# GpSimd start-up writes and low-rank operand splitting, with the first-batch wait conditions, in the four-layer fp32r kernel

A Trainium2 kernel in raw Bass, reviewed for correctness before it was run.

## The reference

~~~python
import numpy as np
import jax
import jax.numpy as jnp
def _softmax(x, axis=-1):
    return jax.nn.softmax(x, axis=axis)
def _gelu(x):
    return jax.nn.gelu(x, approximate=True)
def _silu(x):
    return jax.nn.silu(x)
def _sigmoid(x):
    return jax.nn.sigmoid(x)
def _layernorm(x, axis=-1, eps=1e-05):
    m = jnp.mean(x, axis=axis, keepdims=True)
    v = jnp.var(x, axis=axis, keepdims=True)
    return (x - m) / jnp.sqrt(v + eps)
def _scatter_add(tgt, idx, src, axis=0):
    return tgt.at[idx].add(src)
def _segment_sum(src, seg, n):
    return jax.ops.segment_sum(src, seg, n)
kernel_name = 'mk_cond_resid_d4_seqx_r8_f88727'
def setup_inputs(seed: int=0):
    np.random.seed(seed)
    _w = jnp.asarray
    def _rec_inputs():
        import jax
        import jax.numpy as jnp
        _rk = jax.random.key(seed)
        x = -0.000125 + 0.9999 * jax.random.normal(jax.random.fold_in(_rk, 1), (8, 128, 512), jnp.float32)
        _lenS = 128 - jax.random.randint(jax.random.fold_in(_rk, 7), (8,), 0, max(1, 128 // 4) + 1, jnp.int32)
        _lenS2 = 128 - jax.random.randint(jax.random.fold_in(_rk, 8), (8,), 0, max(1, 128 // 4) + 1, jnp.int32)
        itok_B_6_15 = jax.random.randint(jax.random.fold_in(_rk, 11), (8,), 6, 16, jnp.int32)
        itok_B_0_15 = jax.random.randint(jax.random.fold_in(_rk, 12), (8,), 0, 16, jnp.int32)
        itok_B_9_3973 = jax.random.randint(jax.random.fold_in(_rk, 13), (8,), 9, 3974, jnp.int32)
        itok_B_1_7 = jax.random.randint(jax.random.fold_in(_rk, 14), (8,), 1, 8, jnp.int32)
        return (x, itok_B_6_15, itok_B_0_15, itok_B_9_3973, itok_B_1_7)
    x, itok_B_6_15, itok_B_0_15, itok_B_9_3973, itok_B_1_7 = _rec_inputs()
    def _L0_cond_setup():
        import jax, jax.numpy as jnp
        import numpy as np
        B, S, D_IN, D_OUT = (4, 256, 512, 512)
        RANK, MAX_LORAS = (16, 32)
        key = jax.random.key(seed)
        ks = jax.random.split(key, 6)
        x = jax.random.normal(ks[0], (B, S, D_IN), dtype=jnp.float32)
        adapter_ids = jax.random.randint(ks[1], (B,), 0, MAX_LORAS)
        base_weight = jax.random.normal(ks[2], (D_OUT, D_IN), dtype=jnp.float32) * D_IN ** (-0.5)
        base_bias = jax.random.normal(ks[3], (D_OUT,), dtype=jnp.float32) * 0.01
        lora_A_w = jax.random.normal(ks[4], (MAX_LORAS, RANK, D_IN), dtype=jnp.float32) * D_IN ** (-0.5)
        lora_B_w = jax.random.normal(ks[5], (MAX_LORAS, D_OUT, RANK), dtype=jnp.float32) * RANK ** (-0.5)
        return {'x': x, 'adapter_ids': adapter_ids, 'base_weight': base_weight, 'base_bias': base_bias, 'lora_A_w': lora_A_w, 'lora_B_w': lora_B_w}
    _L0_cond_all = _L0_cond_setup()
    _L0_cond_in = {k: v for k, v in _L0_cond_all.items() if k in ('base_weight', 'base_bias', 'lora_A_w', 'lora_B_w')}
    del _L0_cond_all
    def _L1_cond_setup():
        import jax, jax.numpy as jnp
        import numpy as np
        MAX_LORAS = 16
        IN, OUT = (512, 512)
        B, S = (8, 256)
        key = jax.random.key(seed)
        k1, k2, k3 = jax.random.split(key, 3)
        x = jax.random.normal(k1, (B, S, IN), dtype=jnp.float32)
        adapter_ids = jax.random.randint(k2, (B,), 0, MAX_LORAS)
        weight = jax.random.normal(k3, (MAX_LORAS, OUT, IN), dtype=jnp.float32) * 0.02
        return {'x': x, 'adapter_ids': adapter_ids, 'weight': weight}
    _L1_cond_all = _L1_cond_setup()
    _L1_cond_in = {k: v for k, v in _L1_cond_all.items() if k in ('weight',)}
    del _L1_cond_all
    def _L2_cond_setup():
        import jax, jax.numpy as jnp
        import numpy as np
        from jax import lax
        B, E, T = (32, 64, 512)
        K = 5
        PAD = (K - 1) // 2
        key = jax.random.key(seed)
        k1, k2, k3 = jax.random.split(key, 3)
        x = jax.random.normal(k1, (B, E, T), dtype=jnp.float32)
        length = jax.random.randint(k2, (B,), 1, T + 1, dtype=jnp.int64)
        conv_w = jax.random.normal(k3, (1, 1, K), dtype=jnp.float32) * (1.0 / np.sqrt(K))
        return {'x': x, 'length': length, 'conv_w': conv_w}
    _L2_cond_all = _L2_cond_setup()
    _L2_cond_in = {k: v for k, v in _L2_cond_all.items() if k in ('conv_w',)}
    del _L2_cond_all
    def _L3_cond_setup():
        import jax, jax.numpy as jnp
        import numpy as np
        B, S, D_IN, D_OUT = (4, 256, 512, 512)
        N_ADAPTERS, MAX_RANK = (8, 16)
        key = jax.random.key(seed)
        ks = jax.random.split(key, 7)
        x = jax.random.normal(ks[0], (B, S, D_IN), dtype=jnp.float32)
        weight = jax.random.normal(ks[1], (D_OUT, D_IN), dtype=jnp.float32) * (1.0 / np.sqrt(D_IN))
        bias = jax.random.normal(ks[2], (D_OUT,), dtype=jnp.float32) * 0.01
        lora_a_weights = jax.random.normal(ks[3], (N_ADAPTERS, MAX_RANK, D_IN), dtype=jnp.float32) * (1.0 / np.sqrt(D_IN))
        lora_b_weights = jax.random.normal(ks[4], (N_ADAPTERS, D_OUT, MAX_RANK), dtype=jnp.float32) * 0.02
        scaling_factors = jax.random.uniform(ks[5], (N_ADAPTERS,), dtype=jnp.float32, minval=0.5, maxval=2.0)
        adapter_id = jax.random.randint(ks[6], (B,), 0, N_ADAPTERS, dtype=jnp.int64)
        return {'x': x, 'weight': weight, 'bias': bias, 'lora_a_weights': lora_a_weights, 'lora_b_weights': lora_b_weights, 'scaling_factors': scaling_factors, 'adapter_id': adapter_id}
    _L3_cond_all = _L3_cond_setup()
    _L3_cond_in = {k: v for k, v in _L3_cond_all.items() if k in ('weight', 'bias', 'lora_a_weights', 'lora_b_weights', 'scaling_factors')}
    del _L3_cond_all
    return {'x': x, 'itok_B_6_15': itok_B_6_15, 'itok_B_0_15': itok_B_0_15, 'itok_B_9_3973': itok_B_9_3973, 'itok_B_1_7': itok_B_1_7, 'L0_cond_base_weight': _L0_cond_in['base_weight'], 'L0_cond_base_bias': _L0_cond_in['base_bias'], 'L0_cond_lora_A_w': _L0_cond_in['lora_A_w'], 'L0_cond_lora_B_w': _L0_cond_in['lora_B_w'], 'L1_cond_weight': _L1_cond_in['weight'], 'L2_cond_conv_w': _L2_cond_in['conv_w'], 'L3_cond_weight': _L3_cond_in['weight'], 'L3_cond_bias': _L3_cond_in['bias'], 'L3_cond_lora_a_weights': _L3_cond_in['lora_a_weights'], 'L3_cond_lora_b_weights': _L3_cond_in['lora_b_weights'], 'L3_cond_scaling_factors': _L3_cond_in['scaling_factors']}
def reference(x, itok_B_6_15, itok_B_0_15, itok_B_9_3973, itok_B_1_7, L0_cond_base_weight, L0_cond_base_bias, L0_cond_lora_A_w, L0_cond_lora_B_w, L1_cond_weight, L2_cond_conv_w, L3_cond_weight, L3_cond_bias, L3_cond_lora_a_weights, L3_cond_lora_b_weights, L3_cond_scaling_factors):
    import jax
    import jax.numpy as jnp
    def _L0_cond_ref(x, adapter_ids, base_weight, base_bias, lora_A_w, lora_B_w):
        import jax, jax.numpy as jnp
        import numpy as np
        B, S, D_IN, D_OUT = (4, 256, 512, 512)
        RANK, MAX_LORAS = (16, 32)
        result = jnp.einsum('bsd,od->bso', x, base_weight) + base_bias
        A = lora_A_w[adapter_ids]
        Bw = lora_B_w[adapter_ids]
        h = jnp.einsum('bsd,brd->bsr', x, A)
        lora_out = jnp.einsum('bsr,bor->bso', h, Bw)
        result = result + lora_out
        return result.astype(x.dtype)
    def _L1_cond_ref(x, adapter_ids, weight):
        import jax, jax.numpy as jnp
        import numpy as np
        MAX_LORAS = 16
        IN, OUT = (512, 512)
        B, S = (8, 256)
        w = weight[adapter_ids]
        return jnp.einsum('bsi,boi->bso', x, w)
    def _L2_cond_ref(x, length, conv_w):
        import jax, jax.numpy as jnp
        import numpy as np
        from jax import lax
        B, E, T = (32, 64, 512)
        K = 5
        PAD = (K - 1) // 2
        mask = (jnp.arange(T)[None, :] < length[:, None]).astype(x.dtype)
        denom = length.astype(x.dtype)[:, None]
        y = jnp.einsum('bet,bt->be', x, mask) / denom
        yc = lax.conv_general_dilated(y[:, None, :], conv_w, window_strides=(1,), padding=[(PAD, PAD)], dimension_numbers=('NCH', 'OIH', 'NCH'))[:, 0, :]
        gate = jax.nn.sigmoid(yc)
        return x * gate[:, :, None]
    def _L3_cond_ref(x, weight, bias, lora_a_weights, lora_b_weights, scaling_factors, adapter_id):
        import jax, jax.numpy as jnp
        import numpy as np
        B, S, D_IN, D_OUT = (4, 256, 512, 512)
        N_ADAPTERS, MAX_RANK = (8, 16)
        base = jnp.einsum('bsi,oi->bso', x, weight) + bias
        a_sel = lora_a_weights[adapter_id]
        b_sel = lora_b_weights[adapter_id]
        scale = scaling_factors[adapter_id]
        low = jnp.einsum('bsi,bri->bsr', x, a_sel)
        delta = jnp.einsum('bsr,bor->bso', low, b_sel)
        return base + scale[:, None, None] * delta
    x = x + _L0_cond_ref(x, itok_B_6_15, L0_cond_base_weight, L0_cond_base_bias, L0_cond_lora_A_w, L0_cond_lora_B_w)
    x = x + _L1_cond_ref(x, itok_B_0_15, L1_cond_weight)
    x = x + _L2_cond_ref(x, itok_B_9_3973, L2_cond_conv_w)
    x = x + _L3_cond_ref(x, L3_cond_weight, L3_cond_bias, L3_cond_lora_a_weights, L3_cond_lora_b_weights, L3_cond_scaling_factors, itok_B_1_7)
    return x
_drawn_inputs = setup_inputs
def setup_inputs(seed=0):
    import zlib
    import numpy as np
    out = dict(_drawn_inputs(seed))
    spreads = {}
    factors = {'L0_cond_base_bias': 8.0,
     'L2_cond_conv_w': 4.502,
     'L3_cond_bias': 24.372,
     'L3_cond_scaling_factors': 3.035}
    for name, (base, spread) in spreads.items():
        noise = np.random.default_rng([zlib.crc32(name.encode()), seed]).standard_normal(out[name].shape)
        drawn = base * np.exp(spread * noise) if base else spread * noise
        out[name] = jnp.asarray(drawn.astype(out[name].dtype))
    for name, factor in factors.items():
        out[name] = (out[name] * factor).astype(out[name].dtype)
    return out
~~~

## The kernel before

This version failed with a data race:

~~~text
RaceCondition: Serialization hazard (Pool instruction with Q7 core 6 writing SBUF partitions 96-111 then Pool instruction with Q7 core 0 writing SBUF partitions 96-111): the earlier instruction is Pool instruction #9 and engine Pool is only synchronized with Pool instructions through #7 when the current instruction issues; two Q7 cores both reading, or both writing, the same 16 SBUF partitions at the same time can corrupt data and hang the Pool engine (seen on trn2 hardware). Make the Pool engine wait for the earlier instruction's completion before it issues the current one.
Earlier instruction:
I-393 :  PL TensorScalarAffineSelect out=[dt.float32@identity_halo_set:[[132, 128], [1, 132]]] in=[R[Pool_val_1065353216_394], dt.float32@identity_halo_set:[[132, 128], [1, 132]]] base=2 pattern=[[-1, 132]] channel_multiplier=1 compare_op=AluOpType.not_equal fill_value=nan  update:S[identity_ready]++1
Current instruction:
I-396 :  PL Memset out=[dt.float32@h0_cat_set+12288:[[128, 32], [1, 128]]] mode=Const constant=0  update:S[h0_static]++1
~~~

~~~python
from contextlib import ExitStack
import concourse.bass as bass
from concourse import mybir
from concourse.alu_op_type import AluOpType as ALU
ACT = mybir.ActivationFunctionType
F32 = mybir.dt.float32
F32R = mybir.dt.float32r
I32 = mybir.dt.int32
P = 128
B, S, D = 8, 128, 512
C = D // P
R = 16
TAPS = 5
HALO = (TAPS - 1) // 2
G = 32
LOW = 3 * G
DMA = 16
class Batch:
    def __init__(self, index, rounds, slot):
        self.index, self.rounds, self.slot = index, rounds, slot
    def shift(self, by):
        moved = self.slot + by
        return Batch(self.index + by, self.rounds + moved // 2, moved % 2)
def fixed(n):
    return Batch(n, n // 2, n % 2)
def layers_kernel(nc, xT, len_dram, id0, id1, id3, w0T, bias0, a0T, b0T, w1T, conv_w, w3T, bias3, a3T, b3T, scales, out):
    ctx = ExitStack()
    with ctx:
        def sb(name, shape, dt=F32):
            return ctx.enter_context(nc.sbuf_tensor(name, shape, dt))
        def psum(name):
            return ctx.enter_context(nc.psum_tensor(name, [P, D], F32))
        def sem(name):
            return ctx.enter_context(nc.semaphore(name))
        def sems(name, n):
            return [sem(f"{name}_{k}") for k in range(n)]
        x_raw = sb("x_raw", [P, 2, D])
        w0_raw = sb("w0_raw", [P, C, D])
        w1_raw = sb("w1_raw", [P, 2, C * D])
        w3_raw = sb("w3_raw", [P, C, D])
        a_raw = [sb(f"a{n}_raw", [P, 2, C, R]) for n in (0, 3)]
        b_raw = [sb(f"b{n}_raw", [P, 2, D]) for n in (0, 3)]
        scale = sb("scale", [P, 2])
        xT_hi, xT_lo = sb("xT_hi", [P, 2, D], F32R), sb("xT_lo", [P, 2, D], F32R)
        x1T_hi, x1T_lo = sb("x1T_hi", [P, D], F32R), sb("x1T_lo", [P, D], F32R)
        x2T_hi, x2T_lo = sb("x2T_hi", [P, D], F32R), sb("x2T_lo", [P, D], F32R)
        w0_hi, w0_lo = sb("w0_hi", [P, C, D], F32R), sb("w0_lo", [P, C, D], F32R)
        w1_hi, w1_lo = sb("w1_hi", [P, 2, C * D], F32R), sb("w1_lo", [P, 2, C * D], F32R)
        w3_hi, w3_lo = sb("w3_hi", [P, C, D], F32R), sb("w3_lo", [P, C, D], F32R)
        a_cat = [sb(f"a{n}_cat", [P, 2, C, 3, 2, R], F32R) for n in (0, 3)]
        b_cat = [sb(f"b{n}_cat", [P, 2, D], F32R) for n in (0, 3)]
        h_cat = [sb(f"h{n}_cat", [P, S], F32R) for n in (0, 3)]
        x1 = sb("x1", [P, 2, D])
        x2 = sb("x2", [P, D])
        masked = sb("masked", [P, D])
        x4 = sb("x4", [P, 2, D])
        identity_halo = sb("identity_halo", [P, P + 2 * HALO])
        identity = identity_halo[:, HALO:HALO + P]
        position = sb("position", [P, D])
        conv_taps = sb("conv_taps", [P, TAPS])
        band = sb("band", [P, P])
        bias3_rows = sb("bias3_rows", [P, D])
        bias0_raw = sb("bias0_raw", [P, D])
        bias0_hi = sb("bias0_hi", [P, D], F32R)
        bias0_lo = sb("bias0_lo", [P, D])
        length_int = sb("length_int", [P, B], I32)
        length = sb("length", [P, B])
        inv_length = sb("inv_length", [P, B])
        row_sum = sb("row_sum", [P, 1])
        gate = sb("gate", [P, 1])
        gate_plus_1 = sb("gate_plus_1", [P, 1])
        ps_l0, ps_l1, ps_l3 = psum("ps_l0"), psum("ps_l1"), psum("ps_l3")
        ps_x1T, ps_x2T = psum("ps_x1T"), psum("ps_x2T")
        ps_low = [psum("ps_low0"), psum("ps_low3")]
        ps_conv = psum("ps_conv")
        x_loaded, w1_loaded = sems("x_loaded", 2), sems("w1_loaded", 2)
        ab_loaded = [sems("ab0_loaded", 2), sems("ab3_loaded", 2)]
        w0_loaded, w3_loaded = sems("w0_loaded", C), sem("w3_loaded")
        bias0_loaded, small_loaded, bias3_loaded = sem("bias0_loaded"), sem("small_loaded"), sem("bias3_loaded")
        stored = sems("stored", 2)
        identity_zeroed, identity_ready, position_ready = sem("identity_zeroed"), sem("identity_ready"), sem("position_ready")
        h0_static, b_zeroed = sem("h0_static"), sem("b_zeroed")
        bias0_step, bias0_ready = sem("bias0_step"), sem("bias0_ready")
        length_ready, inv_length_ready = sem("length_ready"), sem("inv_length_ready")
        band_step, w0_plus_i, w3_plus_i = sem("band_step"), sem("w0_plus_i"), sem("w3_plus_i")
        w0_hi_ready, w0_split, w3_hi_ready, w3_split = sem("w0_hi_ready"), sem("w0_split"), sem("w3_hi_ready"), sem("w3_split")
        xT_hi_ready, xT_split = sem("xT_hi_ready"), sem("xT_split")
        w1_hi_ready, w1_split = sem("w1_hi_ready"), sem("w1_split")
        a_hi_ready, b_hi_ready = [sem("a0_hi_ready"), sem("a3_hi_ready")], [sem("b0_hi_ready"), sem("b3_hi_ready")]
        ab_split = [sem("ab0_split"), sem("ab3_split")]
        low_done = [sem("low0_done"), sem("low3_done")]
        h_hi_ready, h_split = [sem("h0_hi_ready"), sem("h3_hi_ready")], [sem("h0_split"), sem("h3_split")]
        l0_done, l1_done, l3_done = sem("l0_done"), sem("l1_done"), sem("l3_done")
        x1_ready, x2_ready = sem("x1_ready"), sem("x2_ready")
        x1T_done, x1T_hi_ready, x1T_split = sem("x1T_done"), sem("x1T_hi_ready"), sem("x1T_split")
        x2T_done, x2T_hi_ready, x2T_split = sem("x2T_done"), sem("x2T_hi_ready"), sem("x2T_split")
        row_sum_ready, conv_done, gate_ready, gate_plus_ready = sem("row_sum_ready"), sem("conv_done"), sem("gate_ready"), sem("gate_plus_ready")
        x4_ready = sem("x4_ready")
        AB_LOADS = [4, 5]
        W1_HALVES = [slice(k * C * D // 2, (k + 1) * C * D // 2) for k in range(2)]
        block = ctx.enter_context(nc.Block())
        @block.sync
        def _(sp):
            def load_x(b):
                if b.rounds is not 0:
                    sp.wait_ge(xT_split, b.index - 1)
                sp.dma_start(x_raw[:, b.slot, :], xT[bass.ds(b.index, 1), :, :].rearrange("b p n -> (b p) n")).then_inc(x_loaded[b.slot], DMA)
            def load_w1(b):
                which = sp.value_load(id1[0:1, bass.ds(b.index, 1)], min_val=0, max_val=w1T.shape[0] - 1)
                if b.rounds is not 0:
                    sp.wait_ge(w1_split, 2 * (b.index - 1))
                sp.dma_start(w1_raw[:, b.slot, :], w1T[bass.ds(which, 1), :, :].rearrange("b p n -> (b p) n")).then_inc(w1_loaded[b.slot], DMA)
            def load_ab(b, n):
                ids, a_dram, b_dram = ((id0, a0T, b0T), (id3, a3T, b3T))[n]
                which = sp.value_load(ids[0:1, bass.ds(b.index, 1)], min_val=0, max_val=a_dram.shape[0] - 1)
                if b.rounds is not 0:
                    sp.wait_ge(ab_split[n], 2 * (b.index - 1))
                    if n == 1:
                        sp.wait_ge(h_split[1], b.index - 1)
                else:
                    sp.wait_ge(b_zeroed, n + 1)
                landed = ab_loaded[n][b.slot]
                sp.dma_start(a_raw[n][:, b.slot, :, :].rearrange("p c r -> p (c r)"),
                             a_dram[bass.ds(which, 1), :, :].rearrange("b p n -> (b p) n")).then_inc(landed, DMA)
                for g in range(3):
                    sp.dma_start(b_raw[n][g * G:(g + 1) * G, b.slot, :],
                                 b_dram[bass.ds(which, 1), :, :].rearrange("b r n -> (b r) n")).then_inc(landed, DMA)
                if n == 1:
                    sp.dma_start(scale[:, b.slot:b.slot + 1], scales[0:1, bass.ds(which, 1)].partition_broadcast(P)).then_inc(landed, DMA)
            load_x(fixed(0))
            for c in range(C):
                sp.dma_start(w0_raw[:, c, :], w0T[:, c * D:(c + 1) * D]).then_inc(w0_loaded[c], DMA)
            load_ab(fixed(0), 0)
            load_w1(fixed(0))
            sp.dma_start(bias0_raw[LOW:LOW + 1, :], bias0).then_inc(bias0_loaded, DMA)
            sp.dma_start(bias0_raw[LOW + 1:LOW + 2, :], bias0).then_inc(bias0_loaded, DMA)
            sp.dma_start(length_int[:, :], len_dram.partition_broadcast(P)).then_inc(small_loaded, DMA)
            sp.dma_start(conv_taps[:, :], conv_w.partition_broadcast(P)).then_inc(small_loaded, DMA)
            load_x(fixed(1))
            load_ab(fixed(1), 0)
            load_w1(fixed(1))
            sp.dma_start(w3_raw[:, :, :].rearrange("p c n -> p (c n)"), w3T).then_inc(w3_loaded, DMA)
            sp.dma_start(bias3_rows[:, :], bias3.partition_broadcast(P)).then_inc(bias3_loaded, DMA)
            load_ab(fixed(0), 1)
            load_ab(fixed(1), 1)
            with sp.Fori(1, B // 2) as j:
                for slot in range(2):
                    b = Batch(2 * j + slot, j, slot)
                    load_x(b)
                    load_ab(b, 0)
                    load_w1(b)
                    load_ab(b, 1)
        @block.gpsimd
        def _(pool):
            for n in range(2):
                nc.gpsimd.memset(b_raw[n][:, :, :], 0.0).then_inc(b_zeroed, 1)
            nc.gpsimd.memset(identity_halo[:, :], 0.0).then_inc(identity_zeroed, 1)
            pool.wait_ge(identity_zeroed, 1)
            nc.gpsimd.affine_select(out=identity_halo[:, :], in_=identity_halo[:, :], compare_op=ALU.not_equal, fill=1.0,
                                    base=HALO, pattern=[[-1, P + 2 * HALO]], channel_multiplier=1).then_inc(identity_ready, 1)
            nc.gpsimd.memset(h_cat[0][LOW:P, :].bitcast(F32), 0.0).then_inc(h0_static, 1)
            pool.wait_ge(h0_static, 1)
            nc.gpsimd.memset(h_cat[0][LOW:LOW + 2, :].bitcast(F32), 1.0).then_inc(h0_static, 1)
            nc.gpsimd.iota(position[:, :], pattern=[[1, D]], base=0, channel_multiplier=0,
                           allow_small_or_imprecise_dtypes=True).then_inc(position_ready, 1)
            def split_ab(b, n):
                a_in = a_raw[n][:, b.slot, :, :].unsqueeze(2).broadcast_to([P, C, 3, R])
                a_hi, a_lo = a_cat[n][:, b.slot, :, :, 0, :], a_cat[n][:, b.slot, :, :, 1, :]
                b_in, b_out = b_raw[n][0:LOW, b.slot, :], b_cat[n][0:LOW, b.slot, :]
                pool.wait_ge(ab_loaded[n][b.slot], DMA * AB_LOADS[n] * (b.rounds + 1))
                if b.rounds is not 0:
                    pool.wait_ge((l0_done, l3_done)[n], b.index - 1)
                nc.gpsimd.tensor_copy(a_hi, a_in).then_inc(a_hi_ready[n], 1)
                nc.gpsimd.tensor_copy(b_out, b_in).then_inc(b_hi_ready[n], 1)
                pool.wait_ge(a_hi_ready[n], b.index + 1)
                nc.gpsimd.tensor_tensor(a_lo, a_in, a_hi.bitcast(F32), ALU.subtract).then_inc(ab_split[n], 1)
                pool.wait_ge(b_hi_ready[n], b.index + 1)
                nc.gpsimd.tensor_tensor(b_out[G:2 * G, :], b_in[G:2 * G, :], b_out[G:2 * G, :].bitcast(F32),
                                        ALU.subtract).then_inc(ab_split[n], 1)
            split_ab(fixed(0), 0)
            split_ab(fixed(1), 0)
            split_ab(fixed(0), 1)
            split_ab(fixed(1), 1)
            with pool.Fori(1, B // 2) as j:
                for slot in range(2):
                    for n in range(2):
                        split_ab(Batch(2 * j + slot, j, slot), n)
        @block.scalar
        def _(act):
            def x_hi(b):
                act.wait_ge(x_loaded[b.slot], DMA * (b.rounds + 1))
                if b.rounds is not 0:
                    act.wait_ge(l0_done, b.index - 1)
                nc.scalar.copy(xT_hi[:, b.slot, :], x_raw[:, b.slot, :]).then_inc(xT_hi_ready, 1)
            def w1_hi_half(b, half):
                if half == 0:
                    act.wait_ge(w1_loaded[b.slot], DMA * (b.rounds + 1))
                    if b.rounds is not 0:
                        act.wait_ge(l1_done, b.index - 1)
                cols = W1_HALVES[half]
                nc.scalar.copy(w1_hi[:, b.slot, cols], w1_raw[:, b.slot, cols]).then_inc(w1_hi_ready, 1)
            def h0_hi(b):
                act.wait_ge(low_done[0], b.index + 1)
                nc.scalar.copy(h_cat[0][0:LOW, :], ps_low[0][0:LOW, 0:S]).then_inc(h_hi_ready[0], 1)
            def h3_hi(b):
                act.wait_ge(low_done[1], b.index + 1)
                act.wait_ge(ab_loaded[1][b.slot], DMA * AB_LOADS[1] * (b.rounds + 1))
                nc.scalar.activation(h_cat[1][0:LOW, :], ps_low[1][0:LOW, 0:S], ACT.Copy,
                                     scale=scale[0:LOW, b.slot:b.slot + 1]).then_inc(h_hi_ready[1], 1)
            def copy_x1(b):
                act.wait_ge(l0_done, b.index + 1)
                if b.rounds is not 0:
                    act.wait_ge(x2_ready, b.index - 1)
                nc.scalar.copy(x1[:, b.slot, :], ps_l0[:, :]).then_inc(x1_ready, 1)
            def x1T_hi_part(b):
                act.wait_ge(x1T_done, b.index + 1)
                if b.index is not 0:
                    act.wait_ge(l1_done, b.index)
                nc.scalar.copy(x1T_hi[:, :], ps_x1T[:, :]).then_inc(x1T_hi_ready, 1)
            def x2T_hi_part(b):
                act.wait_ge(x2T_done, b.index + 1)
                if b.index is not 0:
                    act.wait_ge(l3_done, b.index)
                nc.scalar.copy(x2T_hi[:, :], ps_x2T[:, :]).then_inc(x2T_hi_ready, 1)
            def gate_rows(b):
                act.wait_ge(conv_done, b.index + 1)
                if b.index is 0:
                    act.wait_ge(inv_length_ready, 1)
                else:
                    act.wait_ge(gate_plus_ready, b.index)
                nc.scalar.activation(gate[:, :], ps_conv[:, 0:1], ACT.Sigmoid,
                                     scale=inv_length[:, bass.ds(b.index, 1)]).then_inc(gate_ready, 1)
            def store(b):
                act.wait_ge(x4_ready, b.index + 1)
                act.dma_start(out[bass.ds(b.index, 1), :, :].rearrange("b s n -> (b s) n"), x4[:, b.slot, :]).then_inc(stored[b.slot], DMA)
            x_hi(fixed(0))
            for c in range(C):
                act.wait_ge(w0_plus_i, c + 1)
                nc.scalar.copy(w0_hi[:, c, :], w0_raw[:, c, :]).then_inc(w0_hi_ready, 1)
            h0_hi(fixed(0))
            w1_hi_half(fixed(0), 0)
            copy_x1(fixed(0))
            w1_hi_half(fixed(0), 1)
            x1T_hi_part(fixed(0))
            x_hi(fixed(1))
            w1_hi_half(fixed(1), 0)
            w1_hi_half(fixed(1), 1)
            for c in range(C):
                act.wait_ge(w3_plus_i, c + 1)
                nc.scalar.copy(w3_hi[:, c, :], w3_raw[:, c, :]).then_inc(w3_hi_ready, 1)
            def step(b, last=False):
                before, after = b.shift(-1), b.shift(1)
                h0_hi(b)
                x2T_hi_part(before)
                copy_x1(b)
                gate_rows(before)
                h3_hi(before)
                if not last:
                    w1_hi_half(after, 0)
                x1T_hi_part(b)
                if not last:
                    x_hi(after)
                    w1_hi_half(after, 1)
                store(before)
            with act.Fori(0, B // 2 - 1) as j:
                for half in range(2):
                    step(Batch(2 * j, j, 0).shift(1 + half))
            step(fixed(B - 1), last=True)
            x2T_hi_part(fixed(B - 1))
            gate_rows(fixed(B - 1))
            h3_hi(fixed(B - 1))
            store(fixed(B - 1))
            for slot in range(2):
                act.wait_ge(stored[slot], DMA * (B // 2))
        @block.vector
        def _(dve):
            def subtract(out_, full, hi):
                return nc.vector.tensor_tensor(out_, full, hi.bitcast(F32), ALU.subtract)
            def x_lo(b):
                dve.wait_ge(xT_hi_ready, b.index + 1)
                subtract(xT_lo[:, b.slot, :], x_raw[:, b.slot, :], xT_hi[:, b.slot, :]).then_inc(xT_split, 1)
            def w1_lo_half(b, half):
                cols = W1_HALVES[half]
                dve.wait_ge(w1_hi_ready, 2 * b.index + half + 1)
                subtract(w1_lo[:, b.slot, cols], w1_raw[:, b.slot, cols], w1_hi[:, b.slot, cols]).then_inc(w1_split, 1)
            def h0_lo(b):
                dve.wait_ge(h_hi_ready[0], b.index + 1)
                subtract(h_cat[0][2 * G:LOW, :], ps_low[0][2 * G:LOW, 0:S], h_cat[0][2 * G:LOW, :]).then_inc(h_split[0], 1)
            def h3_lo(b):
                dve.wait_ge(h_hi_ready[1], b.index + 1)
                nc.vector.scalar_tensor_tensor(out=h_cat[1][2 * G:LOW, :], in0=ps_low[1][2 * G:LOW, 0:S],
                                               scalar=scale[2 * G:LOW, b.slot:b.slot + 1], in1=h_cat[1][2 * G:LOW, :].bitcast(F32),
                                               op0=ALU.mult, op1=ALU.subtract).then_inc(h_split[1], 1)
            def x1T_lo_part(b):
                dve.wait_ge(x1T_hi_ready, b.index + 1)
                subtract(x1T_lo[:, :], ps_x1T[:, :], x1T_hi[:, :]).then_inc(x1T_split, 1)
            def x2T_lo_part(b):
                dve.wait_ge(x2T_hi_ready, b.index + 1)
                subtract(x2T_lo[:, :], ps_x2T[:, :], x2T_hi[:, :]).then_inc(x2T_split, 1)
            def sum_x2(b):
                dve.wait_ge(l1_done, b.index + 1)
                if b.index is not 0:
                    dve.wait_ge(x2T_done, b.index)
                    dve.wait_ge(row_sum_ready, b.index)
                nc.vector.tensor_tensor(x2[:, :], ps_l1[:, :], x1[:, b.slot, :], ALU.add).then_inc(x2_ready, 1)
                dve.wait_ge(x2_ready, b.index + 1)
                if b.index is not 0:
                    dve.wait_ge(conv_done, b.index)
                nc.vector.scalar_tensor_tensor(out=masked[:, :], in0=position[:, :], scalar=length[:, bass.ds(b.index, 1)], in1=x2[:, :],
                                               op0=ALU.is_lt, op1=ALU.mult, accum_out=row_sum[:, :]).then_inc(row_sum_ready, 1)
            def add_1_to_gate(b):
                dve.wait_ge(gate_ready, b.index + 1)
                if b.index is not 0:
                    dve.wait_ge(x4_ready, b.index)
                nc.vector.tensor_scalar(gate_plus_1[:, :], gate[:, :], 1.0, None, ALU.add).then_inc(gate_plus_ready, 1)
            def result(b):
                dve.wait_ge(l3_done, b.index + 1)
                dve.wait_ge(gate_plus_ready, b.index + 1)
                if b.rounds is not 0:
                    dve.wait_ge(stored[b.slot], DMA * b.rounds)
                nc.vector.scalar_tensor_tensor(out=x4[:, b.slot, :], in0=ps_l3[:, :], scalar=gate_plus_1[:, 0:1], in1=bias3_rows[:, :],
                                               op0=ALU.mult, op1=ALU.add).then_inc(x4_ready, 1)
            def add_identity(w_raw, done):
                for c in range(C):
                    if done is w0_plus_i:
                        dve.wait_ge(w0_loaded[c], DMA)
                    diagonal = w_raw[:, c, c * P:(c + 1) * P]
                    nc.vector.tensor_tensor(diagonal, diagonal, identity, ALU.add).then_inc(done, 1)
                    yield c
            x_lo(fixed(0))
            dve.wait_ge(identity_ready, 1)
            def w_lo(c, w_lo_, w_raw, w_hi_, hi_ready, split):
                dve.wait_ge(hi_ready, c + 1)
                subtract(w_lo_[:, c, :], w_raw[:, c, :], w_hi_[:, c, :]).then_inc(split, 1)
            for c in add_identity(w0_raw, w0_plus_i):
                if c:
                    w_lo(c - 1, w0_lo, w0_raw, w0_hi, w0_hi_ready, w0_split)
            w_lo(C - 1, w0_lo, w0_raw, w0_hi, w0_hi_ready, w0_split)
            rows = slice(LOW, LOW + 2)
            dve.wait_ge(bias0_loaded, 2 * DMA)
            nc.vector.tensor_copy(bias0_hi[rows, :], bias0_raw[rows, :]).then_inc(bias0_step, 1)
            dve.wait_ge(bias0_step, 1)
            subtract(bias0_lo[rows, :], bias0_raw[rows, :], bias0_hi[rows, :]).then_inc(bias0_step, 1)
            dve.wait_ge(bias0_step, 2)
            nc.vector.tensor_scalar(bias0_lo[rows, :], bias0_lo[rows, :], identity[rows, LOW + 1:LOW + 2], None, ALU.mult).then_inc(bias0_step, 1)
            for slot in range(2):
                nc.vector.memset(b_cat[0][LOW:P, slot, :].bitcast(F32), 0.0).then_inc(bias0_step, 1)
            dve.wait_ge(bias0_step, 5)
            for slot in range(2):
                nc.vector.scalar_tensor_tensor(out=b_cat[0][rows, slot, :], in0=bias0_hi[rows, :].bitcast(F32), scalar=identity[rows, LOW:LOW + 1],
                                               in1=bias0_lo[rows, :], op0=ALU.mult, op1=ALU.add).then_inc(bias0_ready, 1)
            h0_lo(fixed(0))
            w1_lo_half(fixed(0), 0)
            w1_lo_half(fixed(0), 1)
            x1T_lo_part(fixed(0))
            x_lo(fixed(1))
            dve.wait_ge(small_loaded, 2 * DMA)
            nc.vector.tensor_copy(length[:, :], length_int[:, :]).then_inc(length_ready, 1)
            dve.wait_ge(length_ready, 1)
            nc.vector.reciprocal(inv_length[:, :], length[:, :]).then_inc(inv_length_ready, 1)
            dve.wait_ge(position_ready, 1)
            sum_x2(fixed(0))
            w1_lo_half(fixed(1), 0)
            w1_lo_half(fixed(1), 1)
            for t in range(TAPS):
                ones_at = identity_halo[:, t:t + P]
                if t == 0:
                    nc.vector.tensor_scalar(band[:, :], ones_at, conv_taps[:, 0:1], None, ALU.mult).then_inc(band_step, 1)
                else:
                    dve.wait_ge(band_step, t)
                    nc.vector.scalar_tensor_tensor(out=band[:, :], in0=ones_at, scalar=conv_taps[:, t:t + 1], in1=band[:, :],
                                                   op0=ALU.mult, op1=ALU.add).then_inc(band_step, 1)
            dve.wait_ge(w3_loaded, DMA)
            for c in add_identity(w3_raw, w3_plus_i):
                pass
            for c in range(C):
                w_lo(c, w3_lo, w3_raw, w3_hi, w3_hi_ready, w3_split)
            dve.wait_ge(bias3_loaded, DMA)
            def step(b, last=False):
                before, after = b.shift(-1), b.shift(1)
                h0_lo(b)
                x2T_lo_part(before)
                h3_lo(before)
                if not last:
                    w1_lo_half(after, 0)
                x1T_lo_part(b)
                if not last:
                    x_lo(after)
                add_1_to_gate(before)
                result(before)
                if not last:
                    w1_lo_half(after, 1)
                sum_x2(b)
            with dve.Fori(0, B // 2 - 1) as j:
                for half in range(2):
                    step(Batch(2 * j, j, 0).shift(1 + half))
            step(fixed(B - 1), last=True)
            x2T_lo_part(fixed(B - 1))
            h3_lo(fixed(B - 1))
            add_1_to_gate(fixed(B - 1))
            result(fixed(B - 1))
        @block.tensor
        def _(pe):
            def low_rank(b, n, hi, lo):
                pe.wait_ge(ab_split[n], 2 * (b.index + 1))
                for c in range(C):
                    a = a_cat[n][:, b.slot, c, :, :, :].rearrange("p g k r -> p (g k r)")
                    for k, part in enumerate((hi, lo)):
                        last = nc.tensor.matmul(ps_low[n][0:LOW, 0:S], a, part[:, c * P:(c + 1) * P],
                                                start=(c == 0 and k == 0), stop=(c == C - 1 and k == 1))
                last.then_inc(low_done[n], 1)
            def product(ps, chunks, hi, lo, w_hi_, w_lo_, last_stops=False):
                for c in chunks:
                    rows, cols = slice(c * P, (c + 1) * P), slice(c * D, (c + 1) * D)
                    nc.tensor.matmul(ps[:, :], hi[:, rows], w_hi_[:, cols], start=(c == 0), stop=False)
                    nc.tensor.matmul(ps[:, :], lo[:, rows], w_hi_[:, cols], start=False, stop=False)
                    last = nc.tensor.matmul(ps[:, :], hi[:, rows], w_lo_[:, cols], start=False, stop=(last_stops and c == C - 1))
                return last
            def add_low_rank(b, n, ps, rows):
                pe.wait_ge(h_split[n], b.index + 1)
                return nc.tensor.matmul(ps[:, :], h_cat[n][0:rows, :], b_cat[n][0:rows, b.slot, :], start=False, stop=True)
            def transposes(ps, rows, done):
                for c in range(C):
                    last = nc.tensor.transpose(ps[:, c * P:(c + 1) * P], rows[:, c * P:(c + 1) * P], identity)
                last.then_inc(done, 1)
            w0 = [w[:, :, :].rearrange("p c n -> p (c n)") for w in (w0_hi, w0_lo)]
            w3 = [w[:, :, :].rearrange("p c n -> p (c n)") for w in (w3_hi, w3_lo)]
            def transpose_x1(b):
                pe.wait_ge(x1_ready, b.index + 1)
                transposes(ps_x1T, x1[:, b.slot, :], x1T_done)
            def transpose_x2(b):
                pe.wait_ge(x2_ready, b.index + 1)
                transposes(ps_x2T, x2, x2T_done)
            def layer0(b, between):
                hi, lo = xT_hi[:, b.slot, :], xT_lo[:, b.slot, :]
                pe.wait_ge(xT_split, b.index + 1)
                low_rank(b, 0, hi, lo)
                product(ps_l0, range(C // 2), hi, lo, *w0)
                between()
                product(ps_l0, range(C // 2, C), hi, lo, *w0)
                add_low_rank(b, 0, ps_l0, P).then_inc(l0_done, 1)
            def layer3(b, between):
                pe.wait_ge(x2T_split, b.index + 1)
                pe.wait_ge(row_sum_ready, b.index + 1)
                if b.index is not 0:
                    pe.wait_ge(gate_ready, b.index)
                nc.tensor.matmul(ps_conv[:, 0:1], band[:, :], row_sum[:, :], start=True, stop=True).then_inc(conv_done, 1)
                low_rank(b, 1, x2T_hi, x2T_lo)
                if b.index is not 0:
                    pe.wait_ge(x4_ready, b.index)
                product(ps_l3, range(C // 2), x2T_hi, x2T_lo, *w3)
                between()
                product(ps_l3, range(C // 2, C), x2T_hi, x2T_lo, *w3)
                add_low_rank(b, 1, ps_l3, LOW).then_inc(l3_done, 1)
            def layer1(b):
                pe.wait_ge(x1T_split, b.index + 1)
                w1 = [w[:, b.slot, :] for w in (w1_hi, w1_lo)]
                for half in range(2):
                    pe.wait_ge(w1_split, 2 * b.index + half + 1)
                    last = product(ps_l1, range(half * C // 2, (half + 1) * C // 2), x1T_hi, x1T_lo, *w1, last_stops=True)
                last.then_inc(l1_done, 1)
            first = fixed(0)
            pe.wait_ge(xT_split, 1)
            for c in range(C):
                pe.wait_ge(w0_split, c + 1)
                product(ps_l0, [c], xT_hi[:, 0, :], xT_lo[:, 0, :], *w0)
            low_rank(first, 0, xT_hi[:, 0, :], xT_lo[:, 0, :])
            pe.wait_ge(h0_static, 2)
            pe.wait_ge(bias0_ready, 2)
            add_low_rank(first, 0, ps_l0, P).then_inc(l0_done, 1)
            transpose_x1(first)
            layer1(first)
            def step(b):
                before = b.shift(-1)
                layer0(b, lambda: transpose_x2(before))
                layer3(before, lambda: transpose_x1(b))
                layer1(b)
            pe.wait_ge(band_step, TAPS)
            pe.wait_ge(w3_split, C)
            with pe.Fori(0, B // 2 - 1) as j:
                for half in range(2):
                    step(Batch(2 * j, j, 0).shift(1 + half))
            step(fixed(B - 1))
            last_batch = fixed(B - 1)
            transpose_x2(last_batch)
            layer3(last_batch, lambda: None)
def kernel(**inputs):
    import numpy as np
    import concourse.bacc as bacc
    from concourse.bass_utils import run_bass_kernel_spmd
    given = {name: np.asarray(a) for name, a in inputs.items()}
    def row(a):
        return a.reshape(1, -1)
    def features_first(w):
        *lead, rows, _ = w.shape
        w = w.reshape(*lead, rows, C, P)
        k = len(lead)
        return w.transpose(*range(k), k + 2, k + 1, k).reshape(*lead, P, C * rows)
    def rank_rows(w):
        w = w.transpose(0, 2, 1)
        return np.concatenate([w, w], axis=1)
    laid_out = {
        "xT": features_first(given["x"]),
        "lengths": row(given["itok_B_9_3973"]),
        "id0": row(given["itok_B_6_15"]),
        "id1": row(given["itok_B_0_15"]),
        "id3": row(given["itok_B_1_7"]),
        "w0T": features_first(given["L0_cond_base_weight"]),
        "bias0": row(given["L0_cond_base_bias"]),
        "a0T": features_first(given["L0_cond_lora_A_w"]),
        "b0T": rank_rows(given["L0_cond_lora_B_w"]),
        "w1T": features_first(given["L1_cond_weight"]),
        "conv_w": row(given["L2_cond_conv_w"]),
        "w3T": features_first(given["L3_cond_weight"]),
        "bias3": row(given["L3_cond_bias"]),
        "a3T": features_first(given["L3_cond_lora_a_weights"]),
        "b3T": rank_rows(given["L3_cond_lora_b_weights"]),
        "scales": row(given["L3_cond_scaling_factors"]),
    }
    nc = bacc.Bacc("TRN2", target_bir_lowering=False, num_devices=1)
    arrays, args = {}, []
    for name, a in laid_out.items():
        a = np.ascontiguousarray(a)
        arrays[f"{name}_dram"] = a
        args.append(nc.dram_tensor(f"{name}_dram", a.shape, mybir.dt.from_np(a.dtype), kind="ExternalInput").ap())
    out = nc.dram_tensor("out_dram", (B, S, D), F32, kind="ExternalOutput").ap()
    layers_kernel(nc, *args, out)
    result = run_bass_kernel_spmd(nc, [arrays], core_ids=[0])
    return result.results[0]["out_dram"]
~~~

## The change

The kernel runs four conditional residual layers over eight batches. The matmul operands of layers 0, 1 and 3 are split into fp32r high and low parts, and hand-placed semaphores keep five engines in a software pipeline. This revision makes every GpSimd instruction start at partition 0, so each Q7 core keeps the same sixteen partitions. To do that it moves the constant rows of `h_cat[0]` to the Vector engine and puts the low half of `b` in rows 0 to 31; it also drops the `b_raw` memsets, which nothing needs. It also replaces the identity tests on batch numbers with explicit `is_first` and `in_first_pair` flags, and forms the `a` high part by adding a zero column.

~~~diff
--- before.py
+++ after.py
@@ -17,13 +17,17 @@
 DMA = 16
 class Batch:
     def __init__(self, index, rounds, slot):
         self.index, self.rounds, self.slot = index, rounds, slot
+        self.is_first = isinstance(index, int) and index == 0
+        self.in_first_pair = isinstance(index, int) and index < 2
     def shift(self, by):
         moved = self.slot + by
         return Batch(self.index + by, self.rounds + moved // 2, moved % 2)
 def fixed(n):
     return Batch(n, n // 2, n % 2)
+def in_pair(pair, member):
+    return Batch(2 * pair, pair, 0).shift(member)
 def layers_kernel(nc, xT, len_dram, id0, id1, id3, w0T, bias0, a0T, b0T, w1T, conv_w, w3T, bias3, a3T, b3T, scales, out):
     ctx = ExitStack()
     with ctx:
         def sb(name, shape, dt=F32):
@@ -67,8 +71,9 @@
         length = sb("length", [P, B])
         inv_length = sb("inv_length", [P, B])
         row_sum = sb("row_sum", [P, 1])
         gate = sb("gate", [P, 1])
+        zero = sb("zero", [P, 1])
         gate_plus_1 = sb("gate_plus_1", [P, 1])
         ps_l0, ps_l1, ps_l3 = psum("ps_l0"), psum("ps_l1"), psum("ps_l3")
         ps_x1T, ps_x2T = psum("ps_x1T"), psum("ps_x2T")
         ps_low = [psum("ps_low0"), psum("ps_low3")]
@@ -78,9 +83,9 @@
         w0_loaded, w3_loaded = sems("w0_loaded", C), sem("w3_loaded")
         bias0_loaded, small_loaded, bias3_loaded = sem("bias0_loaded"), sem("small_loaded"), sem("bias3_loaded")
         stored = sems("stored", 2)
         identity_zeroed, identity_ready, position_ready = sem("identity_zeroed"), sem("identity_ready"), sem("position_ready")
-        h0_static, b_zeroed = sem("h0_static"), sem("b_zeroed")
+        h0_static, zero_ready = sem("h0_static"), sem("zero_ready")
         bias0_step, bias0_ready = sem("bias0_step"), sem("bias0_ready")
         length_ready, inv_length_ready = sem("length_ready"), sem("inv_length_ready")
         band_step, w0_plus_i, w3_plus_i = sem("band_step"), sem("w0_plus_i"), sem("w3_plus_i")
         w0_hi_ready, w0_split, w3_hi_ready, w3_split = sem("w0_hi_ready"), sem("w0_split"), sem("w3_hi_ready"), sem("w3_split")
@@ -101,25 +106,23 @@
         block = ctx.enter_context(nc.Block())
         @block.sync
         def _(sp):
             def load_x(b):
-                if b.rounds is not 0:
+                if not b.in_first_pair:
                     sp.wait_ge(xT_split, b.index - 1)
                 sp.dma_start(x_raw[:, b.slot, :], xT[bass.ds(b.index, 1), :, :].rearrange("b p n -> (b p) n")).then_inc(x_loaded[b.slot], DMA)
             def load_w1(b):
                 which = sp.value_load(id1[0:1, bass.ds(b.index, 1)], min_val=0, max_val=w1T.shape[0] - 1)
-                if b.rounds is not 0:
+                if not b.in_first_pair:
                     sp.wait_ge(w1_split, 2 * (b.index - 1))
                 sp.dma_start(w1_raw[:, b.slot, :], w1T[bass.ds(which, 1), :, :].rearrange("b p n -> (b p) n")).then_inc(w1_loaded[b.slot], DMA)
             def load_ab(b, n):
                 ids, a_dram, b_dram = ((id0, a0T, b0T), (id3, a3T, b3T))[n]
                 which = sp.value_load(ids[0:1, bass.ds(b.index, 1)], min_val=0, max_val=a_dram.shape[0] - 1)
-                if b.rounds is not 0:
+                if not b.in_first_pair:
                     sp.wait_ge(ab_split[n], 2 * (b.index - 1))
                     if n == 1:
                         sp.wait_ge(h_split[1], b.index - 1)
-                else:
-                    sp.wait_ge(b_zeroed, n + 1)
                 landed = ab_loaded[n][b.slot]
                 sp.dma_start(a_raw[n][:, b.slot, :, :].rearrange("p c r -> p (c r)"),
                              a_dram[bass.ds(which, 1), :, :].rearrange("b p n -> (b p) n")).then_inc(landed, DMA)
                 for g in range(3):
@@ -144,59 +147,56 @@
             load_ab(fixed(0), 1)
             load_ab(fixed(1), 1)
             with sp.Fori(1, B // 2) as j:
                 for slot in range(2):
-                    b = Batch(2 * j + slot, j, slot)
+                    b = in_pair(j, slot)
                     load_x(b)
                     load_ab(b, 0)
                     load_w1(b)
                     load_ab(b, 1)
         @block.gpsimd
         def _(pool):
-            for n in range(2):
-                nc.gpsimd.memset(b_raw[n][:, :, :], 0.0).then_inc(b_zeroed, 1)
+            nc.gpsimd.memset(zero[:, :], 0.0).then_inc(zero_ready, 1)
             nc.gpsimd.memset(identity_halo[:, :], 0.0).then_inc(identity_zeroed, 1)
             pool.wait_ge(identity_zeroed, 1)
             nc.gpsimd.affine_select(out=identity_halo[:, :], in_=identity_halo[:, :], compare_op=ALU.not_equal, fill=1.0,
                                     base=HALO, pattern=[[-1, P + 2 * HALO]], channel_multiplier=1).then_inc(identity_ready, 1)
-            nc.gpsimd.memset(h_cat[0][LOW:P, :].bitcast(F32), 0.0).then_inc(h0_static, 1)
-            pool.wait_ge(h0_static, 1)
-            nc.gpsimd.memset(h_cat[0][LOW:LOW + 2, :].bitcast(F32), 1.0).then_inc(h0_static, 1)
             nc.gpsimd.iota(position[:, :], pattern=[[1, D]], base=0, channel_multiplier=0,
                            allow_small_or_imprecise_dtypes=True).then_inc(position_ready, 1)
             def split_ab(b, n):
                 a_in = a_raw[n][:, b.slot, :, :].unsqueeze(2).broadcast_to([P, C, 3, R])
                 a_hi, a_lo = a_cat[n][:, b.slot, :, :, 0, :], a_cat[n][:, b.slot, :, :, 1, :]
                 b_in, b_out = b_raw[n][0:LOW, b.slot, :], b_cat[n][0:LOW, b.slot, :]
                 pool.wait_ge(ab_loaded[n][b.slot], DMA * AB_LOADS[n] * (b.rounds + 1))
-                if b.rounds is not 0:
+                if not b.in_first_pair:
                     pool.wait_ge((l0_done, l3_done)[n], b.index - 1)
-                nc.gpsimd.tensor_copy(a_hi, a_in).then_inc(a_hi_ready[n], 1)
+                nc.gpsimd.tensor_tensor(a_hi, a_in, zero[:, :].unsqueeze(2).unsqueeze(3).broadcast_to([P, C, 3, R]), ALU.add).then_inc(a_hi_ready[n], 1)
                 nc.gpsimd.tensor_copy(b_out, b_in).then_inc(b_hi_ready[n], 1)
                 pool.wait_ge(a_hi_ready[n], b.index + 1)
                 nc.gpsimd.tensor_tensor(a_lo, a_in, a_hi.bitcast(F32), ALU.subtract).then_inc(ab_split[n], 1)
                 pool.wait_ge(b_hi_ready[n], b.index + 1)
-                nc.gpsimd.tensor_tensor(b_out[G:2 * G, :], b_in[G:2 * G, :], b_out[G:2 * G, :].bitcast(F32),
+                nc.gpsimd.tensor_tensor(b_out[0:G, :], b_in[0:G, :], b_out[0:G, :].bitcast(F32),
                                         ALU.subtract).then_inc(ab_split[n], 1)
+            pool.wait_ge(zero_ready, 1)
             split_ab(fixed(0), 0)
             split_ab(fixed(1), 0)
             split_ab(fixed(0), 1)
             split_ab(fixed(1), 1)
             with pool.Fori(1, B // 2) as j:
                 for slot in range(2):
                     for n in range(2):
-                        split_ab(Batch(2 * j + slot, j, slot), n)
+                        split_ab(in_pair(j, slot), n)
         @block.scalar
         def _(act):
             def x_hi(b):
                 act.wait_ge(x_loaded[b.slot], DMA * (b.rounds + 1))
-                if b.rounds is not 0:
+                if not b.in_first_pair:
                     act.wait_ge(l0_done, b.index - 1)
                 nc.scalar.copy(xT_hi[:, b.slot, :], x_raw[:, b.slot, :]).then_inc(xT_hi_ready, 1)
             def w1_hi_half(b, half):
                 if half == 0:
                     act.wait_ge(w1_loaded[b.slot], DMA * (b.rounds + 1))
-                    if b.rounds is not 0:
+                    if not b.in_first_pair:
                         act.wait_ge(l1_done, b.index - 1)
                 cols = W1_HALVES[half]
                 nc.scalar.copy(w1_hi[:, b.slot, cols], w1_raw[:, b.slot, cols]).then_inc(w1_hi_ready, 1)
             def h0_hi(b):
@@ -208,26 +208,24 @@
                 nc.scalar.activation(h_cat[1][0:LOW, :], ps_low[1][0:LOW, 0:S], ACT.Copy,
                                      scale=scale[0:LOW, b.slot:b.slot + 1]).then_inc(h_hi_ready[1], 1)
             def copy_x1(b):
                 act.wait_ge(l0_done, b.index + 1)
-                if b.rounds is not 0:
+                if not b.in_first_pair:
                     act.wait_ge(x2_ready, b.index - 1)
                 nc.scalar.copy(x1[:, b.slot, :], ps_l0[:, :]).then_inc(x1_ready, 1)
             def x1T_hi_part(b):
                 act.wait_ge(x1T_done, b.index + 1)
-                if b.index is not 0:
+                if not b.is_first:
                     act.wait_ge(l1_done, b.index)
                 nc.scalar.copy(x1T_hi[:, :], ps_x1T[:, :]).then_inc(x1T_hi_ready, 1)
             def x2T_hi_part(b):
                 act.wait_ge(x2T_done, b.index + 1)
-                if b.index is not 0:
+                if not b.is_first:
                     act.wait_ge(l3_done, b.index)
                 nc.scalar.copy(x2T_hi[:, :], ps_x2T[:, :]).then_inc(x2T_hi_ready, 1)
             def gate_rows(b):
                 act.wait_ge(conv_done, b.index + 1)
-                if b.index is 0:
-                    act.wait_ge(inv_length_ready, 1)
-                else:
+                if not b.is_first:
                     act.wait_ge(gate_plus_ready, b.index)
                 nc.scalar.activation(gate[:, :], ps_conv[:, 0:1], ACT.Sigmoid,
                                      scale=inv_length[:, bass.ds(b.index, 1)]).then_inc(gate_ready, 1)
             def store(b):
@@ -247,8 +245,9 @@
             w1_hi_half(fixed(1), 1)
             for c in range(C):
                 act.wait_ge(w3_plus_i, c + 1)
                 nc.scalar.copy(w3_hi[:, c, :], w3_raw[:, c, :]).then_inc(w3_hi_ready, 1)
+            act.wait_ge(inv_length_ready, 1)
             def step(b, last=False):
                 before, after = b.shift(-1), b.shift(1)
                 h0_hi(b)
                 x2T_hi_part(before)
@@ -263,9 +262,9 @@
                     w1_hi_half(after, 1)
                 store(before)
             with act.Fori(0, B // 2 - 1) as j:
                 for half in range(2):
-                    step(Batch(2 * j, j, 0).shift(1 + half))
+                    step(in_pair(j, 1 + half))
             step(fixed(B - 1), last=True)
             x2T_hi_part(fixed(B - 1))
             gate_rows(fixed(B - 1))
             h3_hi(fixed(B - 1))
@@ -298,26 +297,26 @@
                 dve.wait_ge(x2T_hi_ready, b.index + 1)
                 subtract(x2T_lo[:, :], ps_x2T[:, :], x2T_hi[:, :]).then_inc(x2T_split, 1)
             def sum_x2(b):
                 dve.wait_ge(l1_done, b.index + 1)
-                if b.index is not 0:
+                if not b.is_first:
                     dve.wait_ge(x2T_done, b.index)
                     dve.wait_ge(row_sum_ready, b.index)
                 nc.vector.tensor_tensor(x2[:, :], ps_l1[:, :], x1[:, b.slot, :], ALU.add).then_inc(x2_ready, 1)
                 dve.wait_ge(x2_ready, b.index + 1)
-                if b.index is not 0:
+                if not b.is_first:
                     dve.wait_ge(conv_done, b.index)
                 nc.vector.scalar_tensor_tensor(out=masked[:, :], in0=position[:, :], scalar=length[:, bass.ds(b.index, 1)], in1=x2[:, :],
                                                op0=ALU.is_lt, op1=ALU.mult, accum_out=row_sum[:, :]).then_inc(row_sum_ready, 1)
             def add_1_to_gate(b):
                 dve.wait_ge(gate_ready, b.index + 1)
-                if b.index is not 0:
+                if not b.is_first:
                     dve.wait_ge(x4_ready, b.index)
                 nc.vector.tensor_scalar(gate_plus_1[:, :], gate[:, :], 1.0, None, ALU.add).then_inc(gate_plus_ready, 1)
             def result(b):
                 dve.wait_ge(l3_done, b.index + 1)
                 dve.wait_ge(gate_plus_ready, b.index + 1)
-                if b.rounds is not 0:
+                if not b.in_first_pair:
                     dve.wait_ge(stored[b.slot], DMA * b.rounds)
                 nc.vector.scalar_tensor_tensor(out=x4[:, b.slot, :], in0=ps_l3[:, :], scalar=gate_plus_1[:, 0:1], in1=bias3_rows[:, :],
                                                op0=ALU.mult, op1=ALU.add).then_inc(x4_ready, 1)
             def add_identity(w_raw, done):
@@ -335,8 +334,11 @@
             for c in add_identity(w0_raw, w0_plus_i):
                 if c:
                     w_lo(c - 1, w0_lo, w0_raw, w0_hi, w0_hi_ready, w0_split)
             w_lo(C - 1, w0_lo, w0_raw, w0_hi, w0_hi_ready, w0_split)
+            nc.vector.memset(h_cat[0][LOW:P, :].bitcast(F32), 0.0).then_inc(h0_static, 1)
+            dve.wait_ge(h0_static, 1)
+            nc.vector.memset(h_cat[0][LOW:LOW + 2, :].bitcast(F32), 1.0).then_inc(h0_static, 1)
             rows = slice(LOW, LOW + 2)
             dve.wait_ge(bias0_loaded, 2 * DMA)
             nc.vector.tensor_copy(bias0_hi[rows, :], bias0_raw[rows, :]).then_inc(bias0_step, 1)
             dve.wait_ge(bias0_step, 1)
@@ -392,9 +394,9 @@
                     w1_lo_half(after, 1)
                 sum_x2(b)
             with dve.Fori(0, B // 2 - 1) as j:
                 for half in range(2):
-                    step(Batch(2 * j, j, 0).shift(1 + half))
+                    step(in_pair(j, 1 + half))
             step(fixed(B - 1), last=True)
             x2T_lo_part(fixed(B - 1))
             h3_lo(fixed(B - 1))
             add_1_to_gate(fixed(B - 1))
@@ -441,13 +443,13 @@
                 add_low_rank(b, 0, ps_l0, P).then_inc(l0_done, 1)
             def layer3(b, between):
                 pe.wait_ge(x2T_split, b.index + 1)
                 pe.wait_ge(row_sum_ready, b.index + 1)
-                if b.index is not 0:
+                if not b.is_first:
                     pe.wait_ge(gate_ready, b.index)
                 nc.tensor.matmul(ps_conv[:, 0:1], band[:, :], row_sum[:, :], start=True, stop=True).then_inc(conv_done, 1)
                 low_rank(b, 1, x2T_hi, x2T_lo)
-                if b.index is not 0:
+                if not b.is_first:
                     pe.wait_ge(x4_ready, b.index)
                 product(ps_l3, range(C // 2), x2T_hi, x2T_lo, *w3)
                 between()
                 product(ps_l3, range(C // 2, C), x2T_hi, x2T_lo, *w3)
@@ -478,9 +480,9 @@
             pe.wait_ge(band_step, TAPS)
             pe.wait_ge(w3_split, C)
             with pe.Fori(0, B // 2 - 1) as j:
                 for half in range(2):
-                    step(Batch(2 * j, j, 0).shift(1 + half))
+                    step(in_pair(j, 1 + half))
             step(fixed(B - 1))
             last_batch = fixed(B - 1)
             transpose_x2(last_batch)
             layer3(last_batch, lambda: None)
~~~

## The check

The check is the build for the chip, then a run in the instruction-level simulator with its race detector on. The run must end, and the outputs must be finite and agree with the reference within bounds. The ways it can end:

A. it passes
B. a data race: two accesses to the same memory (SBUF, PSUM or DRAM) that nothing orders, a PSUM bank conflict among them
C. a semaphore race: a wait that different increments can meet, or an increment or clear that is not ordered with a wait and can change what the wait sees
D. deadlock or hang: instructions wait on each other for ever, whether the build finds the cycle, the simulator stops, or the run times out
E. NaN or inf turns up in an output or on the way
F. wrong values: finite, but they differ from the reference by more than the check allows
G. a read of memory that was never written or still holds another tile's data, or an access out of bounds
H. the build refuses the kernel: no space, an operand or instruction that the hardware rules do not allow, or a check of the builder such as low-precision accumulation
I. the chip stops the program with an error

## The review, before the run

**Pool cores (the earlier failure).** The old report pairs core 6 with core 0 on partitions 96-111, so cores count from an instruction's start partition. After the change the Pool touches `zero`, `identity_halo`, `position`, `a_raw`, `b_raw[0:LOW]`, `a_cat`, `b_cat[0:LOW]` and `b_out[0:G]`. All start at partition 0, so core k always has partitions 16k to 16k+15. The read-after-write pairs have waits: `identity_zeroed`, `zero_ready`, `a_hi_ready[n]` and `b_hi_ready[n]`.

**Moved `h_cat[0]` rows.** The Vector engine zeroes 96:128, waits `h0_static` 1, then writes ones to 96:98. The PE waits `h0_static` 2 before its first 128-row `add_low_rank`. ScalarE and `h0_lo` write only rows 0:96. These memsets wait on nothing the PE has yet to produce, so no cycle appears.

**Dropped `b_raw` memset.** `rank_rows` stacks the 16 ranks twice, giving 32 rows. Three DMAs of 32 fill rows 0:96, which is all that is read. `b_cat[0]` rows 96:128 are zeroed on the Vector engine for both slots, and `bias0_raw` rows 96 and 97 are both loaded. No unwritten read found.

**Low-rank algebra.** `h_cat` groups are hi, hi, lo. `b_cat` groups are now lo, hi, hi. The sum is still h_hi·b_lo + h_hi·b_hi + h_lo·b_hi.

**Flags.** Inside `Fori` the index is an expression, so both flags are false and the waits are emitted. At j=0, `before` is batch 0, and its waits ask for `l3_done`, `x4_ready`, `gate_ready` and `gate_plus_ready` ≥ 0 and `stored[0]` ≥ 0, all already met. `in_pair(j, 1)` is (2j+1, j, slot 1) and `in_pair(j, 2)` is (2j+2, j+1, slot 0). Shifting the latter by -1 gives rounds j, slot 1. `inv_length_ready` is now waited on once before the ScalarE loop.

**Counts.** `AB_LOADS` 4 and 5 match 1+3 and 1+3+1 DMAs. Waits ask for the full 64 or 80 per round, and the next round starts only after `ab_split` ≥ 2(b-1), plus `h_split[1]` for `scale`. `w1_split` rises by 2 per batch and its waits agree. `result(7)` needs `stored[1]` ≥ 48, met by batches 1, 3 and 5. The final wait is 64 per slot.

**Buffer reuse.** `xT_hi` waits `l0_done` ≥ b-1, `w1_hi` waits `l1_done` ≥ b-1, and `a_cat`/`b_cat` wait `l0_done` or `l3_done` ≥ b-1. `x1` waits `x2_ready` ≥ b-1. `x2` waits `x2T_done` and `row_sum_ready`, and `row_sum` waits `conv_done`.

**PSUM.** Eight tensors fill the eight banks. ScalarE reads precede Vector reads through the `*_hi_ready` semaphores. `ps_conv` is guarded by `gate_ready`, `ps_l3` by `x4_ready`, and the others by split or ready waits the PE has already passed. Accumulation groups open together lie in different banks.

**Deadlock.** Step 1 completes: `low_done[0]`=2, `h_split[0]`=2, `x2T_split`=1, `l0_done`=2, `conv_done`=1, `x1T_done`=2, `l3_done`=1, `x4_ready`=1, `l1_done`=2. SP needs only `xT_split` ≥ 1, `w1_split` ≥ 2, `ab_split[0]` and `ab_split[1]` ≥ 2, and `h_split[1]` ≥ 1 for batch 2. Later steps wait on the same or earlier steps.

**Numerics.** Identity in W0 and W3 supplies the residual. Row gating commutes with the layer 3 matmul, and bias3 is added after it. `band` is nonzero at p = m+t-2, as the convolution requires.

**Least trust.** `zero[:, :].unsqueeze(2).unsqueeze(3).broadcast_to([P, C, 3, R])` is a new operand form. It has three free dimensions, like the existing `a_lo` subtract, and its shape equals `a_in`, so the builder should take it. The steady state was not reached by the earlier run.

Chances: A 0.74, B 0.08, C 0.03, D 0.03, E 0.01, F 0.04, G 0.01, H 0.05, I 0.01.

Forecast: A.

## The result

The version passed the check.

## Why

**Pool core layout.** The earlier run decides this. It stopped with "Pool instruction with Q7 core 6 writing SBUF partitions 96-111 then Pool instruction with Q7 core 0 writing SBUF partitions 96-111". A 128-partition `affine_select` was followed by the memset of `h_cat[0][LOW:P, :]`, which starts at partition 96. The detector thus counts cores from an instruction's start partition.

After the change every Pool operand starts at partition 0, so a given group of 16 partitions belongs to the same core in every Pool instruction. Same-engine read-after-write pairs have their waits, of which `zero_ready` is new: `identity_zeroed`, `zero_ready`, `a_hi_ready[n]`, `b_hi_ready[n]`.

The move to `b_out[0:G, :]` belongs to the same repair. With `b_out[G:2 * G, :]`, core 0 would work on partitions 32-47. The next `split_ab` would put core 2 there without a wait on `ab_split`. By the tool's rule that is the same hazard (not run).

**Row order of `b`.** `h_cat` holds hi, hi, lo in its three groups of 32 rows, and `b_cat` now holds lo, hi, hi. The products are still h_hi·b_lo, h_hi·b_hi and h_lo·b_hi. Had the low half gone to rows 64-95, the sum would be twice h_hi·b_hi plus h_lo·b_lo, which is finite and wrong (not run).

**Constant rows on the Vector engine.** The zeros and the ones are ordered by `dve.wait_ge(h0_static, 1)`, and the PE waits `pe.wait_ge(h0_static, 2)` before the 128-row matmul. The memsets stand before `x1T_lo_part(fixed(0))` in the Vector stream. That call waits on a chain from `x1T_done` back through `x1_ready` to `l0_done`, which the PE signals only after its `h0_static` wait. Memsets placed after that call would have closed a cycle (not run).

**Dropped `b_raw` memset.** Three DMAs of 32 rows fill rows 0 to 95, and `split_ab` reads only `0:LOW`. Rows 96 to 127 of `b_cat[0]` come from the Vector memset and the bias rows. Layer 3 contracts only `LOW` rows.

**Batch flags.** In a `Fori` the index is an expression, so `is_first` and `in_first_pair` are false and the waits are emitted. At j = 0 the batch-0 waits ask for 0 and pass.

**`inv_length`.** In the old code the wait stood under `if b.index is 0:` in `gate_rows`. That function is called only with `before` inside `step` and with `fixed(B - 1)`, never with a constant 0, so the wait was never emitted. `act.wait_ge(inv_length_ready, 1)` before the loop now orders the read directly. Without it, order would rest on the later `row_sum_ready` and `conv_done` chain.

**Not settled.** No run isolates the parts. Whether the detector would have objected to `inv_length`, and whether the zero-column add was needed in place of `tensor_copy`, stay open. The earlier run stopped in the start-up, so only the passing run speaks for the steady state.

## On a chip

The Trainium skill's "VectorE: DVE Perf Modes" page warns that dense on-completion increments from several engines can deadlock trn2. This kernel attaches increments to instructions on every engine, and nothing shown says whether the simulator models that. No chip run is shown, so the fp32r splits and the table-based sigmoid are also unmeasured there.

## The review in hindsight

The forecast was right. The deciding step was reading the old report as "cores count from an instruction's start partition" and then listing the Pool operands to find that "All start at partition 0". The group algebra, lo, hi, hi against hi, hi, lo, closed the wrong-values risk that came with moving the rows.

There is an omission. The review says "`inv_length_ready` is now waited on once before the ScalarE loop" as if the wait had only moved. The old branch could never be taken, because no call passes `gate_rows` a constant batch 0. Listing the call sites of `gate_rows` would have shown that this line supplies a wait that was missing.

The place it trusted least, the broadcast `zero` operand, rested on a shape and dimension count that matched the existing subtract. The build accepted it.

## What to carry to other kernels

When hand-synchronised code mixes GpSimd instructions with different start partitions, list the start partition of each operand and ask which core touches which 16 partitions. Where two cores meet on the same partitions, check for a completion wait between the instructions; a common start removes that overlap by the detector's rule, but data dependencies still need their own waits. When such a move permutes rows of one matmul operand, pair the groups with the other operand again, term by term. When a wait sits under a first-iteration test, check that some call site really passes the constant that makes the test true.
